# A change to a kernel

A Trainium2 kernel in raw Bass. Each change is traced through the code before it is run; then its result is given, and at the end why.

## The inputs

From the reference program:

~~~python
kernel_name = 'mk_sandwich_d1_jaxref_r8_37dac5'
~~~

The reference program's inputs, by name, type and shape:

~~~text
L0_attn_x: float32 [2, 1024, 128]
L0_attn_gamma_in: float32 [128]
L0_attn_Wq: float32 [128, 1024]
L0_attn_Wk: float32 [128, 1024]
L0_attn_Wv: float32 [128, 1024]
L0_attn_gnn_w: float32 [2, 64, 64]
L0_attn_gnn_b: float32 [2, 64]
L0_attn_lin_w: float32 [64, 64]
L0_attn_lin_b: float32 [64]
L0_attn_Wo: float32 [1024, 128]
L0_attn_gamma_out: float32 [128]
L0_ffn_wqkv: float32 [2, 128, 1536]
L0_ffn_q_scale: float32 [2, 64]
L0_ffn_k_scale: float32 [2, 64]
L0_ffn_wo: float32 [2, 512, 128]
L0_ffn_ln_g: float32 [2, 128]
L0_ffn_ln_b: float32 [2, 128]
L0_ffn_w1: float32 [2, 128, 682]
L0_ffn_b1: float32 [2, 682]
L0_ffn_w2: float32 [2, 341, 128]
L0_ffn_b2: float32 [2, 128]
~~~

## The kernel

This version passes the check below. Parts that the changes do not touch are left out, as marked.

~~~python
from contextlib import ExitStack
import numpy as np
import concourse.bass as bass
from concourse import mybir
F32 = mybir.dt.float32
F32R = mybir.dt.float32r
BF16 = mybir.dt.bfloat16
ACT = mybir.ActivationFunctionType
ALU = mybir.AluOpType
AX = mybir.AxisListType
P = 128
NB, NT, DM = 2, 1024, 128
NBLK = NT // P
HA, DH = 16, 64
HB = 8
INNER = HB * DH
HID = 341
# ... lines 18 to 20 left out
NH = NB * HA
NA = DEPTH * 16
NG = NA // 4
class Signal:
    def __init__(self, sem, events):
        self.sem = sem
        self.at = {key: i + 1 for i, key in enumerate(events)}
        self.n = 0
    def __getitem__(self, key):
        return self.sem, self.at.get(key, 0)
    def up(self, key):
        self.n += 1
        assert self.at[key] == self.n, (key, self.at[key], self.n)
        return self.sem
class Queue:
    def __init__(self, engine):
        self.e = engine
        self.met = {}
    def wait_ge(self, sem, value):
        if self.met.get(id(sem), 0) < value:
            self.met[id(sem)] = value
            self.e.wait_ge(sem, value)
class Steps:
    def __init__(self, sem):
        self.sem, self.n = sem, 0
    def up(self):
        self.n += 1
        return self.sem
    def now(self):
        return self.sem, self.n
def f32(ap):
    return ap.bitcast(F32)
def program(nc, I, OUT):
    with ExitStack() as ctx:
# ... lines 55 to 58 left out
        def sem(name):
            return ctx.enter_context(nc.semaphore(name))
        def signal(name, events):
            return Signal(sem(name), list(events))
# ... lines 63 to 65 left out
        def bank(k, n=1):
            return PS[:, k * 512:(k + n) * 512]
        x0 = sb(ctx, [P, 16, DM])
        identF = sb(ctx, [P, P])
        gam_in = sb(ctx, [P, 1])
        cm = sb(ctx, [P, 2, P])
        identR = sb(ctx, [P, P], F32R)
# ... lines 73 to 82 left out
        def sb1(shape, dt=F32):
            return sb(first, shape, dt)
        WqD = sb1([P, HA, DH])
        WkD = sb1([P, HA, DH])
        WV2 = sb1([P, HA, P])
        OF = [sb1([P, 8, P]) for _ in range(2)]
# ... lines 89 to 93 left out
        linb = sb1([DH, 1])
        gb = sb1([P, 2, DH])
# ... lines 96 to 115 stand in the diff
        Eh = sb1([P, EC], F32R)
        El = sb1([P, EC], F32R)
# ... lines 118 to 120 left out
        eD = [sb1([P, 8]) for _ in range(2)]
        RT = sb1([66, NT])
        RT2 = sb1([P, NT])
        gZ = [sb1([P, 4, 8]) for _ in range(2)]
# ... lines 125 to 144 left out
        KT = [tile(4 * (NT + DH)).rearrange("p (c n) -> p c n", c=4) for _ in range(NB)]
        QT = [tile(512).rearrange("p (c n) -> p c n", c=4) for _ in range(2)]
# ... lines 147 to 154 left out
        Z = [tile(8) for _ in range(2)]
# ... lines 156 to 177 left out
        NTL = len(tiles)
# ... lines 179 to 183 left out
        def due(k, o):
            q, r = divmod(k - 6, 4)
# ... lines 186 to 193 stand in the diff
        hops = [(t, k) for t in heads for k in (0, 2, 1, 3, 4, 5, 7, 9, 6, 8, 10, 11)]
        cores = [(a, j) for a in range(NA) for j in range(2)]
# ... lines 196 to 199 left out
        norms_ += [("mid", s, k) for k in (8, 10, 12, 14) for s in range(3)]
        norms_ += [("h", q) for q in range(5)] + [("h", 5), ("out", 4), ("h", 6), ("h", 7), ("out", 5), ("out", 6), ("out", 7)]
# ... lines 202 to 211 stand in the diff
        p_hop = signal("p_hop", hops)
        p_hopend = signal("p_hopend", halves)
        p_g2b = signal("p_g2b", heads)
        p_tT = signal("p_tT", halves)
        p_y = signal("p_y", halves)
# ... lines 217 to 225 stand in the diff
        a_ge1 = signal("a_ge1", halves)
        a_f2 = signal("a_f2", halves)
        a_g2 = signal("a_g2", halves)
        a_rt2 = signal("a_rt2", halves)
        a_ge2 = signal("a_ge2", heads)
        a_oft = signal("a_oft", halves)
# ... lines 232 to 238 stand in the diff
        d_nm = signal("d_nm", heads)
        d_ed = signal("d_ed", [(t, jb) for t in heads for jb in range(8)])
        d_el = signal("d_el", by_tile)
        d_ze = signal("d_ze", halves)
        d_deg = signal("d_deg", halves)
        d_pre = signal("d_pre", halves)
        d_o1 = signal("d_o1", halves)
        d_f2 = signal("d_f2", halves)
        d_gl = signal("d_gl", halves)
        d_p1 = signal("d_p1", heads)
        d_lin = signal("d_lin", ["LW", "LB", "ylin"])
        d_began = signal("d_began", range(2))
        d_y = signal("d_y", halves)
        d_var = signal("d_var", norms_)
        d_ln = signal("d_ln", norms_)
        d_res = signal("d_res", [("mid", k) for k in range(0, 16, 2)] + [("out", q) for q in range(4, 8)])
        w_half = signal("w_half", [0])
# ... lines 256 to 262 stand in the diff
        w_p2 = signal("w_p2", heads)
        fence = [Signal(sem("f_" + n), [0]) for n in ("pe", "dve", "act", "pool")]
# ... lines 265 to 303 left out
        w_tab = signal("w_tab", range(2))
        w_pw = signal("w_pw", blocks)
# ... lines 306 to 315 stand in the diff
        def x_ready(k0):
            return d_res["mid", k0 + 2]
# ... lines 318 to 335 left out
        def sync(e):
# ... lines 337 to 340 left out
            e.dma_start(identF[:], I["c_ident"]).then_inc(ld["id"], 16)
            e.dma_start(WqD[:], I["L0_attn_Wq"].rearrange("f (h d) -> f h d", h=HA)).then_inc(ld["wq"], 16)
            e.dma_start(WkD[:], I["L0_attn_Wk"].rearrange("f (h d) -> f h d", h=HA)).then_inc(ld["wk"], 16)
            e.dma_start(gam_in[:], I["L0_attn_gamma_in"].rearrange("(d a) -> d a", a=1)).then_inc(ld["gin"], 16)
            e.dma_start(Wv, I["L0_attn_Wv"]).then_inc(ld["wv"], 16)
            q.wait_ge(*d_zero["w0d"])
# ... lines 347 to 350 left out
            q.wait_ge(*d_zero["WG"])
# ... lines 352 to 359 left out
            for t in range(2):
                e.dma_start(gb[:, t, :], I["L0_attn_gnn_b"][t:t + 1, :].broadcast_to([P, DH])).then_inc(ld["gb"], 16)
# ... lines 362 to 367 stand in the diff
                e.dma_start(tab[:, f], I["c_rot"][f].rearrange("(k p) s d -> p k s d", p=P)).then_inc(ld["tab"], 16)
            for l in range(DEPTH):
                for s, name in enumerate(("L0_ffn_q_scale", "L0_ffn_k_scale")):
                    src = I[name][l:l + 1, :]
                    e.dma_start(qks[l][:, 0, s, :], src.broadcast_to([P, DH])).then_inc(ld[f"s{l}"], 16)
                    e.dma_start(qks[l][:, 1, s, 0:32], src[:, 32:64].broadcast_to([P, 32])).then_inc(ld[f"s{l}"], 16)
                    e.dma_start(qks[l][:, 1, s, 32:64], src[:, 0:32].broadcast_to([P, 32])).then_inc(ld[f"s{l}"], 16)
# ... lines 375 to 388 left out
                for f in range(2):
                    for c, n in CH:
                        src = I["L0_ffn_b1"][l, f * HID + c * P:f * HID + c * P + n].rearrange("(d a) -> d a", a=1)
                        e.dma_start(b1[l][0:n, 3 * f + c:3 * f + c + 1], src).then_inc(w, 16)
# ... lines 393 to 416 left out
        def tensor(e):
            q = Queue(e)
            def turn(g, b):
                q.wait_ge(ld["id"], 16)
# ... lines 421 to 426 left out
            def values():
                q.wait_ge(ld["wv"], 16)
                for g in range(2):
                    for r in range(4):
                        m = e.transpose(bank(4 + g)[:, r * P:(r + 1) * P], Wv[:, (4 * g + r) * P:(4 * g + r + 1) * P], identF[:])
                    m.then_inc(p_val.up(("T", g)), 1)
                q.wait_ge(*a_val["T", 1])
                q.wait_ge(ld["w0"], 32)
                for g in range(2):
# ... lines 436 to 438 left out
                    m.then_inc(p_val.up(("W", g)), 1)
            def linear(g, b):
# ... lines 441 to 444 left out
                elif g < 5:
# ... lines 446 to 449 left out
                    elif g > 1:
                        q.wait_ge(*a_lin[g - 2])
                    m = e.matmul(bank(b), LW[:], WO[0:DH, 4 * g - 4:4 * g, :], start=True, stop=True)
                else:
                    q.wait_ge(*d_vb[1, 1])
# ... lines 455 to 480 stand in the diff
                b, bk, w = t // HA, 6 + c, WR[t % RB]
                q.wait_ge(*d_turn[2 * b + c])
                q.wait_ge(*w_wr[t])
                if t == 0:
                    q.wait_ge(*a_val["W", c])
                elif t == 1:
                    q.wait_ge(*a_lin[3 - c])
                elif t == 2:
                    q.wait_ge(*d_o1[0, 1])
                else:
                    q.wait_ge(*d_y[t - 3, c])
                for k in range(4):
                    o = b * NT + (4 * c + k) * P
                    dst = bank(bk)[:, k * P:(k + 1) * P]
                    e.matmul(dst, xh[:, o:o + P], w[:, 0, :], start=True, stop=False)
                    e.matmul(dst, xh[:, o:o + P], w[:, 1, :], start=False, stop=False)
                    m = e.matmul(dst, xl[:, o:o + P], w[:, 0, :], start=False, stop=True)
                m.then_inc(p_pv.up((t, c)), 1)
            def smax(t, k):
                if t >= NH:
# ... lines 501 to 515 stand in the diff
                diag = c == ib // 4
                m = e.matmul(bank(b)[:, 0:hi - lo], Q1[r][:, ib * P:(ib + 1) * P], K1[r][:, lo:hi], start=True, stop=not diag)
# ... lines 518 to 552 stand in the diff
                m = e.matmul(b[:, 0:n], K2[r][:, jb * P:(jb + 1) * P], Q2[r][:, i0:i0 + n], start=False, stop=not diag)
                if diag:
                    m = e.matmul(b[:, 0:P], identB[:], cmB[:, 1, :], start=False, stop=True)
                m.then_inc(p_sc.up((t, k)), 1)
            def av(t, k):
                if t >= NH:
                    return
# ... lines 560 to 566 stand in the diff
                q.wait_ge(*d_vl[t, 1])
                dst = bank(4)[0:66, i0 - c * 512:512]
                e.matmul(dst, VH[r][:, jb, :], Eh[:, o:o + n], start=(jb == 0), stop=False)
                e.matmul(dst, VL[r][:, jb, :], Eh[:, o:o + n], start=False, stop=False)
                m = e.matmul(dst, VH[r][:, jb, :], El[:, o:o + n], start=False, stop=(jb == 4 * c + 3))
                if jb == 4 * c + 3:
                    m.then_inc(p_av.up((t, c)), 1)
            def graph1(t, c):
                if t >= NH:
                    return
                q.wait_ge(*a_rt[t, c])
# ... lines 578 to 591 left out
            def graph2(t, k):
                if not 0 <= t < NH:
                    return
# ... lines 595 to 601 stand in the diff
                e.matmul(dst, F2[:, jb, :], Eh[:, o:o + n], start=(jb == 0), stop=False)
                e.matmul(dst, F2[:, jb, :], El[:, o:o + n], start=False, stop=False).then_inc(p_hop.up((t, k)), 1)
                if jb == 4 * c + 3:
                    q.wait_ge(*d_gl[t, c])
                    for i in range(4):
                        m = e.matmul(bank(5)[:, i * P:(i + 1) * P], G2[:, 4 * c + i, :], identR[:], start=False, stop=(i == 3))
                    m.then_inc(p_hopend.up((t, c)), 1)
# ... lines 609 to 635 left out
                m.then_inc(p_y.up((t, c)), 1)
# ... lines 637 to 654 stand in the diff
                if t in (6, 7):
# ... lines 656 to 661 left out
                graph2(t - 1, 9)
# ... lines 663 to 708 left out
                av(t, 9)
# ... lines 710 to 727 stand in the diff
                graph2(t, 5)
                graph2(t, 7)
            q.wait_ge(*d_y[NH - 1, 1])
            e.transpose(bank(7)[:, 0:P], identF[:], identF[:]).then_inc(fence[0].up(0), 1)
# ... lines 732 to 756 left out
            def qkT(a, i):
# ... lines 758 to 761 left out
                src = qr[a % 2]
# ... lines 763 to 839 left out
            def gate(g, c, b=FB, free=None):
# ... lines 841 to 843 left out
                q.wait_ge(ld[f"w{l}_"], 192)
                e.matmul(bank(b)[0:n, :], w1[l][:, HID + c * P:HID + c * P + n], HF, start=True,
                         stop=True).then_inc(p_gate.up((g, c)), 1)
            def up(g, c, b=FB, free=None):
                l, n = g // 4, CH[c][1]
                q.wait_ge(*(free or fb_before(("up", g, c))))
                e.matmul(bank(b)[0:n, :], w1[l][:, c * P:c * P + n], HF, start=True, stop=True).then_inc(p_up.up((g, c)), 1)
# ... lines 851 to 912 left out
        def scalar(e):
            q = Queue(e)
            own = Steps(sem("s_act"))
            def turn(g):
# ... lines 917 to 919 left out
                e.activation(xh[:, g * 512:(g + 1) * 512], bank(b), ACT.Copy, scale=gam_in[:, 0:1]).then_inc(a_turn.up(g), 1)
            def values():
                for g in range(2):
                    q.wait_ge(*p_val["T", g])
                    e.copy(WvT[:, g * 512:(g + 1) * 512], bank(4 + g)).then_inc(a_val.up(("T", g)), 1)
                for g in range(2):
                    q.wait_ge(*p_val["W", g])
                    e.copy(WV2[:, 8 * g:8 * g + 8, DH:P], bank(6 + g).rearrange("p (h d) -> p h d", h=8)).then_inc(a_val.up(("W", g)), 1)
# ... lines 928 to 942 stand in the diff
                r = t % RB
                pv = bank(6 + c).rearrange("p (k d) -> p k d", k=4)
                ks = slice(4 * c, 4 * c + 4)
                q.wait_ge(*p_pv[t, c])
                q.wait_ge(*w_n2[t - RB, 1])
                q.wait_ge(*p_av[t - RB, 1])
# ... lines 949 to 959 stand in the diff
                c, jb, i0, n, o = tiles[k]
                b = bank(2 + k % 2)
                q.wait_ge(*p_sc[t, k])
                q.wait_ge(*(d_el[t, k - NS] if k >= NS else d_el[t - 1, k + NTL - NS]))
                q.wait_ge(*p_hop[t - 1, k])
                e.activation(Es[:, k % NS, 0:n], b[:, 0:n], ACT.Exp).then_inc(a_es.up((t, k)), 1)
                e.activation(Eh[:, o:o + n], b[:, 0:n], ACT.Exp).then_inc(a_eh.up((t, k)), 1)
            def av(t, c):
# ... lines 968 to 971 left out
                e.copy(RT[:, c * 512:(c + 1) * 512], bank(4)[0:66, :]).then_inc(a_rt.up((t, c)), 1)
            def feats(t, c):
# ... lines 974 to 981 left out
                e.copy(F2[:, ks, 0:DH], fF[u][:, ks, :]).then_inc(a_f2.up((t, c)), 1)
            def share(t, c):
# ... lines 984 to 988 left out
                e.copy(G2[:, ks, 0:DH], gf[:, ks, :]).then_inc(a_g2.up((t, c)), 1)
            def hopend(t, c):
# ... lines 991 to 994 left out
                e.copy(RT2[:, c * 512:(c + 1) * 512], bank(5)).then_inc(a_rt2.up((t, c)), 1)
# ... lines 996 to 1001 left out
            def tailT(t, c):
# ... lines 1003 to 1006 left out
                e.copy(OFT[:, c * 512:(c + 1) * 512], bank(6 + c)).then_inc(a_oft.up((t, c)), 1)
# ... lines 1008 to 1024 stand in the diff
                    turn(t - 4)
# ... lines 1026 to 1040 left out
                projv(t + 1, 0)
                av(t, 0)
                projv(t + 1, 1)
# ... lines 1044 to 1047 left out
                    linear(4, 6)
                scores(t, 9)
# ... lines 1050 to 1064 stand in the diff
            for f in fence:
                q.wait_ge(*f[0])
            def xT(g):
# ... lines 1068 to 1072 left out
                e.copy(HT[b][0:64, kb * P:kb * P + 512], bank(FB)[0:64, :])
                e.copy(HT[b][64:P, kb * P + 1:kb * P + 513], bank(FB)[64:P, :]).then_inc(a_xT.up(g), 1)
# ... lines 1075 to 1078 left out
            def values2(a):
# ... lines 1080 to 1084 left out
                e.copy(V[:, kb, :], bank(VB)).then_inc(a_vv.up(a), 1)
            def qkT(a, i):
# ... lines 1087 to 1091 left out
                dst = KT[b][:, :, DH + kb * P:DH + (kb + 1) * P] if i else QT[a % 2]
                e.copy(dst, bank(TB).rearrange("p (c n) -> p c n", c=4)).then_inc(a_qk.up((a, i)), 1)
            def exps(a):
# ... lines 1095 to 1097 left out
                for j in range(2):
# ... lines 1099 to 1101 left out
                    for c in range(4):
                        n = 4 * j + c
                        m = e.activation(E[u][:, n, :], bank(SB + j)[:, c * P:(c + 1) * P], ACT.Exp, bias=nmx[u][:, n:n + 1],
                                         scale=sc8[w][:, n:n + 1], accum_out=Z[u][:, n:n + 1])
# ... lines 1106 to 1114 left out
            def outT(a):
# ... lines 1116 to 1119 left out
                e.copy(OT, bank(OB)).then_inc(a_oT.up(a), 1)
            def shift(g, b=FB):
                q.wait_ge(*p_sh[g])
                q.wait_ge(*p_hT[g - 1])
                e.copy(H[:, :, 64:P], bank(b)[:, 0:256].rearrange("p (r d) -> p r d", r=4)).then_inc(a_sh.up(g), 1)
            def hT(g):
# ... lines 1126 to 1128 left out
                q.wait_ge(ld[f"w{l}_"], 192)
                e.activation(HF, bank(FB), ACT.Identity, bias=lnp[l][:, 1:2], scale=lnp[l][:, 0:1]).then_inc(a_hf.up(g), 1)
# ... lines 1131 to 1182 left out
        def gpsimd(e):
            q = Queue(e)
            own = Steps(sem("s_pool"))
# ... lines 1186 to 1188 left out
            def widen(t):
                if t >= NH:
# ... lines 1191 to 1202 stand in the diff
                q.wait_ge(*own.now())
                for i in range(2):
                    m = e.tensor_tensor(dst[1][i], src[i], dst[0][i].bitcast(F32), ALU.subtract)
                m.then_inc(w_wd.up(t), 1)
                q.wait_ge(ld["wv2"], 16)
                q.wait_ge(*a_val["W", 1])
                q.wait_ge(*p_pv[t - 2, 1])
# ... lines 1210 to 1222 stand in the diff
                ks = slice(4 * c, 4 * c + 4)
                q.wait_ge(*d_ze[t, c])
# ... lines 1225 to 1227 left out
                e.tensor_tensor(t1[:, ks, :], vW[t % RB][:, ks, :], gZ[t % 2][:, 1, ks].unsqueeze(2).broadcast_to([P, 4, DH]),
                                ALU.mult).then_inc(w_n2.up((t, c)), 1)
            def feats(t, c):
# ... lines 1231 to 1235 left out
                e.tensor_tensor(gf[:, ks, :], fF[u][:, ks, :], gZ[u][:, 1, ks].unsqueeze(2).broadcast_to([P, 4, DH]),
                                ALU.mult).then_inc(w_gf.up((t, c)), 1)
            def graph2b(t):
# ... lines 1239 to 1243 left out
                e.tensor_tensor(fF[u][:], fF[u][:], gb[:, 1:2, :].broadcast_to([P, 8, DH]), ALU.add).then_inc(w_fb.up(t), 1)
                q.wait_ge(*d_p1[t])
# ... lines 1246 to 1248 left out
            q.wait_ge(*w_half[0])
            power(("in", 0), 0, 4)
# ... lines 1251 to 1271 stand in the diff
                graph1(t, 1)
                widen(t + 3)
# ... lines 1274 to 1277 left out
            def part(l, f, s):
                q.wait_ge(ld["tab"], 32)
                q.wait_ge(ld[f"s{l}"], 96)
                m = e.tensor_tensor(tabl[l][:, f, :, s, :], tab[:, f, :, s, :], qks[l][:, f, s:s + 1, :].broadcast_to([P, 8, DH]), ALU.mult)
                if f and s:
                    m.then_inc(w_tab.up(l), 1)
# ... lines 1284 to 1316 left out
        def vector(e):
            q = Queue(e)
            own = Steps(sem("s_dve"))
            def ln_stats(key, src, a, z, twice=False):
                for k in range(a, z):
                    m = e.bn_stats(st6[:, k, :], src[:, k, :])
                m.then_inc(own.up(), 1)
                q.wait_ge(*own.now())
                for k in range(a, z):
                    m = e.bn_aggr(mv[:, k, :], st6[:, k, :])
                m.then_inc(own.up(), 1)
                q.wait_ge(*own.now())
                e.tensor_scalar(rs[:, a:z], mv[:, a:z, 1], 1.0 + EPS if twice else 1.0, EPS * EPS if twice else EPS,
                                ALU.mult, ALU.add).then_inc(d_var.up(key), 1)
# ... lines 1331 to 1339 left out
            def turn(g, b):
                sl = slice(g * 512, (g + 1) * 512)
                q.wait_ge(*a_turn[g])
                q.wait_ge(ld["gin"], 16)
                e.scalar_tensor_tensor(xl[:, sl], bank(b), gam_in[:, 0:1], f32(xh[:, sl]), ALU.mult,
                                       ALU.subtract).then_inc(d_turn.up(g), 1)
            def linear(g, b):
                q.wait_ge(*p_lin[g])
                if g == 0:
                    q.wait_ge(ld["lb"], 16)
                    q.wait_ge(*d_zero["lw"])
                    e.tensor_copy(LW[:, DH:P], bank(b)[0:DH, 0:DH]).then_inc(d_lin.up("LW"), 1)
                    e.tensor_copy(LBc[:], linb[:].broadcast_to([DH, P])).then_inc(d_lin.up("LB"), 1)
                else:
                    e.tensor_copy(ylin[:], bank(b)[:, 0:P]).then_inc(d_lin.up("ylin"), 1)
                    q.wait_ge(*d_lin["ylin"])
                    began(0)
# ... lines 1357 to 1375 stand in the diff
                r, ks = t % RB, slice(4 * c, 4 * c + 4)
                pv = bank(6 + c).rearrange("p (k d) -> p k d", k=4)
                q.wait_ge(*a_v[t, c])
                q.wait_ge(ld["gb"], 32)
                q.wait_ge(*d_pre[t - RB, 1])
                e.tensor_tensor(VL[r][:, ks, 0:DH], pv[:, :, 0:DH], f32(VH[r][:, ks, 0:DH]), ALU.subtract).then_inc(d_vl.up((t, c)), 1)
                e.tensor_tensor(vB[r][:, ks, :], pv[:, :, 0:DH], gb[:, 0:1, :].broadcast_to([P, 4, DH]), ALU.add).then_inc(d_vb.up((t, c)), 1)
            def smax(t, k):
                if t >= NH:
                    return
                ib, c = UNITS[k]
# ... lines 1387 to 1403 stand in the diff
                c, jb, i0, n, o = tiles[k]
                q.wait_ge(*a_es[t, k])
                if jb >= 4 * c:
                    q.wait_ge(*d_deg[t - 2, 1])
                    q.wait_ge(*(d_ed[t, jb - 1] if jb else d_ed[t - 1, 7]))
                    e.scalar_tensor_tensor(dscr[:], Es[:, k % NS, 0:P], 1.0, identF[:], ALU.mult, ALU.mult,
                                           accum_out=eD[t % 2][:, jb:jb + 1]).then_inc(d_ed.up((t, jb)), 1)
                q.wait_ge(*a_eh[t, k])
                e.tensor_tensor(El[:, o:o + n], Es[:, k % NS, 0:n], f32(Eh[:, o:o + n]), ALU.subtract).then_inc(d_el.up((t, k)), 1)
            def graph1(t, c):
# ... lines 1414 to 1426 left out
                q.wait_ge(*d_p1[t - 2])
                e.tensor_tensor(two(g[:, 1, ks]), z, ed, ALU.subtract).then_inc(d_ze.up((t, c)), 1)
                e.scalar_tensor_tensor(two(g[:, 3, ks]), z, 2.0, ed, ALU.mult, ALU.subtract).then_inc(own.up(), 1)
                deg = own.now()
                e.reciprocal(two(g[:, 2, ks]), z).then_inc(own.up(), 1)
# ... lines 1432 to 1435 left out
                e.tensor_tensor(four(t1[:, ks, :]), four(t1[:, ks, :]), pv[:, :, :, DH:P], ALU.add).then_inc(own.up(), 1)
                q.wait_ge(*own.now())
                q.wait_ge(*d_deg[t, c])
                e.tensor_tensor(t1[:, ks, :], t1[:, ks, :], g[:, 3, ks].unsqueeze(2).broadcast_to([P, 4, DH]),
                                ALU.mult).then_inc(own.up(), 1)
                q.wait_ge(*own.now())
# ... lines 1442 to 1445 left out
                e.tensor_tensor(four(OF[u][:, ks, 0:DH]), pv[:, :, :, 0:DH], four(g[:, 2, ks].unsqueeze(2).broadcast_to([P, 4, DH])),
                                ALU.mult).then_inc(d_o1.up((t, c)), 1)
            def feats(t, c):
# ... lines 1449 to 1452 left out
                e.tensor_tensor(F2[:, ks, DH:P], fF[t % 2][:, ks, :], f32(F2[:, ks, 0:DH]), ALU.subtract).then_inc(d_f2.up((t, c)), 1)
            def share(t, c):
# ... lines 1455 to 1459 left out
                e.tensor_tensor(G2[:, ks, DH:P], gf[:, ks, :], f32(G2[:, ks, 0:DH]), ALU.subtract).then_inc(d_gl.up((t, c)), 1)
            def graph2b(t):
# ... lines 1462 to 1465 left out
                e.tensor_tensor(t3[:], bank(5).rearrange("p (k d) -> p k d", k=8), gZ[t % 2][:, 3, :].unsqueeze(2).broadcast_to([P, 8, DH]),
                                ALU.mult).then_inc(d_p1.up(t), 1)
# ... lines 1468 to 1475 left out
            def onward(k0, s):
                key, z = ("mid", s, k0), k0 + 2
                if s == 0:
# ... lines 1479 to 1483 left out
                    e.tensor_tensor(Y[:, k0:z, :], Y[:, k0:z, :], gam_out[:].unsqueeze(1).broadcast_to([P, 2, DM]), ALU.mult).then_inc(own.up(), 1)
# ... lines 1485 to 1496 left out
            e.memset(w0d[:], 0.0).then_inc(d_zero.up("w0d"), 1)
            e.memset(WG[:], 0.0).then_inc(d_zero.up("WG"), 1)
            e.memset(ini[:, 0, :], 0.0)
            e.memset(ini[:, 1, :], 1.0).then_inc(own.up(), 1)
            q.wait_ge(*own.now())
# ... lines 1502 to 1509 stand in the diff
            turn(0, 0)
            turn(1, 1)
            q.wait_ge(ld["id"], 16)
            q.wait_ge(ld["cm"], 16)
# ... lines 1514 to 1529 stand in the diff
                if t in (6, 7):
# ... lines 1531 to 1567 left out
                scores(t, 11)
# ... lines 1569 to 1580 stand in the diff
                q.wait_ge(*f[0])
# ... lines 1582 to 1605 left out
            def norms(a):
# ... lines 1607 to 1613 left out
                e.tensor_tensor(kr, kr, ss[w][:, 8:16].unsqueeze(2).broadcast_to([P, 8, DH]), ALU.mult).then_inc(d_kn.up(a), 1)
                e.tensor_scalar(sc8[w].rearrange("p (j c) -> p c j", j=2), ss[w][:, 0:8].rearrange("p (c j) -> p c j", j=2),
                                8.0, None, ALU.mult).then_inc(d_sc8.up(a), 1)
            def softmax(a):
# ... lines 1618 to 1620 left out
                for j in range(2):
# ... lines 1622 to 1624 left out
                    e.tensor_reduce(nmx[u][:, n4], bank(SB + j).rearrange("p (c n) -> p c n", c=4), AX.X, ALU.max,
                                    negate=True).then_inc(own.up(), 1)
                    q.wait_ge(*own.now())
                    q.wait_ge(*d_sc8[a])
                    e.tensor_tensor(nmx[u][:, n4], nmx[u][:, n4], sc8[w][:, n4], ALU.mult).then_inc(d_mn.up((a, j)), 1)
            def normalise(a):
# ... lines 1631 to 1633 left out
                for j in range(2):
                    n4 = slice(4 * j, 4 * j + 4)
                    q.wait_ge(*a_ex[a, j])
                    e.reciprocal(rZ[u][:, n4], Z[u][:, n4]).then_inc(own.up(), 1)
                    q.wait_ge(*own.now())
                    e.tensor_tensor(E[u][:, n4, :], E[u][:, n4, :], rZ[u][:, n4].unsqueeze(2).broadcast_to([P, 4, P]),
                                    ALU.mult).then_inc(d_en.up((a, j)), 1)
# ... lines 1641 to 1654 left out
            def up(g, c, b=FB):
                l, n = g // 4, CH[c][1]
                q.wait_ge(*p_up[g, c])
                q.wait_ge(*a_ge[g])
                q.wait_ge(*p_dn[g - 1])
                q.wait_ge(*d_fz["PT"])
                q.wait_ge(ld[f"w{l}_"], 192)
                e.scalar_tensor_tensor(PT[0:n, c, :], bank(b)[0:n, :], b1[l][0:n, c:c + 1], GP[0:n, c, :],
                                       ALU.add, ALU.mult).then_inc(d_up.up((g, c)), 1)
# ... lines 1664 to 1732 left out
def constants():
# ... lines 1734 to 1753 left out
    sc = base[None, :].astype(np.float64) ** power[:, None].astype(np.float64)
    sc = np.concatenate([sc, sc], -1)
# ... lines 1756 to 1759 left out
def kernel(**inputs):
# ... lines 1761 to 1765 left out
    I = {k: nc.dram_tensor("in_" + k, a.shape, mybir.dt.from_np(a.dtype), kind="ExternalInput").ap() for k, a in arrays.items()}
# ... lines 1767 to 1770 left out
~~~

## The check

Each version is built for the chip and then run in the instruction-level simulator with its race detector on. The run must end, and the outputs must be finite and agree with the reference within bounds. A version can fail by a data race, a semaphore race, a deadlock, NaN or inf, wrong values, a read of memory that it has not written, or a refusal by the build. The simulator fills memory that was never written with NaN and refuses most reads of bytes that still belong to an earlier tile.

## Change 1, to the kernel above

~~~diff
--- before.py
+++ after.py
@@ -96,20 +96,21 @@
         cmB = sb1([P, 2, P], BF16)
         ini = sb1([P, 2, 66])
         RB = 2
-        K2 = [sb1([66, NT], F32R) for _ in range(RB)]
+        K2 = [sb1([65, NT], F32R) for _ in range(RB)]
         VH = [sb1([P, 8, 66], F32R) for _ in range(RB)]
         VL = [sb1([P, 8, 66], F32R) for _ in range(RB)]
-        NM = sb1([P, 8, 66], F32R)
+        MR = sb1([8, P], F32R)
+        qsc = sb1([P, 1])
         LW = sb1([DH, P])
         LBc = sb1([DH, P])
         ylin = sb1([P, P])
         xh, xl = sb1([P, 2048], F32R), sb1([P, 2048], F32R)
         Q1 = [sb1([P, NT], F32R) for _ in range(RB)]
         K1 = [sb1([P, NT], F32R) for _ in range(RB)]
-        Q2 = [sb1([66, NT], F32R) for _ in range(RB)]
+        Q2 = [sb1([65, NT], F32R) for _ in range(RB)]
         vB = [sb1([P, 8, DH]) for _ in range(RB)]
         vW = [sb1([P, 8, DH]) for _ in range(RB)]
-        WD = [sb1([P, 2, 2, P], F32R) for _ in range(2)]
+        WD = [sb1([P, 2, P], F32R) for _ in range(2)]
         WR = [sb1([P, 2, P], F32R) for _ in range(2)]
         nm = [sb1([P, 2, 8]) for _ in range(2)]
         EC = 4608
@@ -186,8 +187,6 @@
             q -= o // 4
             return [q] if k < NA and r == o % 4 and 0 <= q < NG else []
         heads = range(NH)
-        projs = [(0, "q", 0), (0, "k", 0), (0, "q", 1), (0, "k", 1), (1, "k", 0), (1, "q", 0), (1, "k", 1), (1, "q", 1)]
-        projs += [(t, w, c) for t in range(2, NH) for w in "qk" for c in range(2)]
         halves = [(t, c) for t in heads for c in range(2)]
         by_tile = [(t, k) for t in heads for k in range(NTL)]
         maxes = [(t, k) for t in heads for k in (range(NTL) if t == 0 else (0, 1, 2, 3, 4, 5, 6, 7, 8, 9, 11, 10))]
@@ -202,10 +201,10 @@
         p_turn = signal("p_turn", range(4))
         p_val = signal("p_val", [("T", 0), ("T", 1), ("W", 0), ("W", 1)])
         p_lin = signal("p_lin", range(6))
-        p_proj = signal("p_proj", projs)
+        p_proj = signal("p_proj", halves)
         p_pv = signal("p_pv", halves)
         p_max = signal("p_max", maxes)
-        p_row = signal("p_row", halves)
+        p_row = signal("p_row", heads)
         p_sc = signal("p_sc", by_tile)
         p_av = signal("p_av", halves)
         p_g1 = signal("p_g1", halves)
@@ -217,9 +216,9 @@
         a_turn = signal("a_turn", range(4))
         a_val = signal("a_val", [("T", 0), ("T", 1), ("W", 0), ("W", 1)])
         a_lin = signal("a_lin", range(1, 5))
-        a_hi = signal("a_hi", projs)
+        a_hi = signal("a_hi", halves)
         a_v = signal("a_v", halves)
-        a_row = signal("a_row", halves)
+        a_row = signal("a_row", heads)
         a_es = signal("a_es", by_tile)
         a_eh = signal("a_eh", by_tile)
         a_rt = signal("a_rt", halves)
@@ -232,7 +231,7 @@
         d_zero = signal("d_zero", ["w0d", "WG", "ini", "lw"])
         d_ident = signal("d_ident", ["R", "B", "cm"])
         d_turn = signal("d_turn", range(4))
-        d_low = signal("d_low", projs)
+        d_low = signal("d_low", halves)
         d_vl = signal("d_vl", halves)
         d_vb = signal("d_vb", halves)
         d_max = signal("d_max", maxes)
@@ -256,7 +255,6 @@
         w_rs = signal("w_rs", norms_)
         w_wd = signal("w_wd", heads)
         w_wr = signal("w_wr", heads)
-        w_q2 = signal("w_q2", halves)
         w_n2 = signal("w_n2", halves)
         w_gf = signal("w_gf", halves)
         w_fb = signal("w_fb", heads)
@@ -306,10 +304,19 @@
         w_sh = signal("w_sh", groups)
         s_out = sem("s_out")
         s_vs = [sem(f"vs{i}") for i in range(4)]
+        s_apart = sem("s_apart")
+        s_twice = sem("s_twice")
+        s_row = sem("s_row")
         ld = {n: sem("l_" + n) for n in ("xa", "xb", "xc", "id", "wq", "wk", "gin", "wv", "w0", "wv2", "cm", "wg", "ww1",
                                          "wo", "lw", "lb", "gb", "wqkv0", "wqkv1", "gout", "tab", "s0", "s1", "band", "shm",
                                          "wo0", "wo1", "w0_", "w1_")}
         ld_x = [(ld["xa"], 16), (ld["xb"], 16), (ld["xc"], 16), (ld["xc"], 16)]
+        def apart(t, c):
+            return s_apart, 32 * (2 * t + c + 1)
+        def twice(t, c):
+            return s_twice, 32 * (2 * t + c + 1)
+        def row_ready(t):
+            return s_row, 16 * (t + 1)
         def vs_ready(a):
             i = a % 4
             return s_vs[i], 16 * sum(1 if b % 8 == 7 else 2 for b in range(i, a + 1, 4))
@@ -362,6 +369,32 @@
             e.dma_start(wqkv0, I["L0_ffn_wqkv"][0]).then_inc(ld["wqkv0"], 16)
             e.dma_start(gam_out[:], I["L0_attn_gamma_out"].rearrange("(a d) -> a d", a=1).broadcast_to([P, DM])).then_inc(ld["gout"], 16)
             e.dma_start(x0[:, 8:16, :], x_tiles[:, 8:16, :]).then_inc(ld["xc"], 16)
+            def part(t):
+                r = t % RB
+                for c in range(2):
+                    sl = slice(c * 512, (c + 1) * 512)
+                    q.wait_ge(*a_hi[t, c])
+                    e.dma_start(f32(Q2[r][0:64, sl]), f32(K1[r][64:128, sl])).then_inc(s_apart, 16)
+                    q.wait_ge(*d_low[t, c])
+                    e.dma_start(f32(K2[r][0:64, sl]), f32(Q1[r][0:64, sl])).then_inc(s_apart, 16)
+            def double(t):
+                r = t % RB
+                for c in range(2):
+                    sl = slice(c * 512, (c + 1) * 512)
+                    q.wait_ge(*apart(t, c))
+                    e.dma_start(f32(K1[r][64:128, sl]), f32(K1[r][0:64, sl])).then_inc(s_twice, 16)
+                    e.dma_start(f32(Q1[r][0:64, sl]), f32(Q2[r][0:64, sl])).then_inc(s_twice, 16)
+            def mrow(t):
+                q.wait_ge(*a_row[t])
+                e.dma_start(f32(Q2[t % RB][64:65, :]).rearrange("a (k p) -> a k p", k=8), f32(MR[:])).then_inc(s_row, 16)
+            part(0)
+            double(0)
+            for t in range(NH):
+                if t + 1 < NH:
+                    part(t + 1)
+                mrow(t)
+                if t + 1 < NH:
+                    double(t + 1)
             for f in fence:
                 q.wait_ge(*f[0])
             for f in range(2):
@@ -455,26 +488,20 @@
                     for h in range(HA):
                         m = e.matmul(bank(b)[:, 0:P], LBc[:], WO[0:DH, h, :], start=(h == 0), stop=(h == HA - 1))
                 m.then_inc(p_lin.up(g), 1)
-            def proj(t, which, c, b):
-                if t >= NH:
-                    return
-                i = "kq".index(which)
+            def proj(t, c, b):
+                if t >= NH:
+                    return
                 x0_, x1_ = t // HA * NT + c * 512, t // HA * NT + (c + 1) * 512
                 q.wait_ge(*d_turn[2 * (t // HA) + c])
                 q.wait_ge(*w_wd[t])
-                if t == 0:
-                    if b > 3:
-                        q.wait_ge(*a_val["T", b - 4])
-                elif t == 1:
-                    q.wait_ge(*d_low[[(0, "q", 0), (0, "k", 0), (0, "q", 1), (0, "k", 1)][b - 2]])
-                elif which == "q":
+                if t == 1:
+                    q.wait_ge(*a_val["T", c])
+                elif t:
                     q.wait_ge(*a_eh[t - 2, 10 + c])
-                else:
-                    q.wait_ge(*d_max[t - 1, 10 + c])
-                e.matmul(bank(b), WD[t % RB][:, 0, i, :], xh[:, x0_:x1_], start=True, stop=False)
-                e.matmul(bank(b), WD[t % RB][:, 1, i, :], xh[:, x0_:x1_], start=False, stop=False)
-                e.matmul(bank(b), WD[t % RB][:, 0, i, :], xl[:, x0_:x1_], start=False,
-                         stop=True).then_inc(p_proj.up((t, which, c)), 1)
+                W = WD[t % RB]
+                e.matmul(bank(b), W[:, 0, :], xh[:, x0_:x1_], start=True, stop=False)
+                e.matmul(bank(b), W[:, 1, :], xh[:, x0_:x1_], start=False, stop=False)
+                e.matmul(bank(b), W[:, 0, :], xl[:, x0_:x1_], start=False, stop=True).then_inc(p_proj.up((t, c)), 1)
             def projv(t, c):
                 if t >= NH:
                     return
@@ -501,15 +528,12 @@
                     return
                 ib, c = UNITS[k]
                 r, b = t % RB, k % 2
-                q.wait_ge(*d_low[t, "q", 1])
-                q.wait_ge(*a_hi[t, "k", 1])
+                q.wait_ge(*twice(t, 1))
                 q.wait_ge(*d_ident["cm"])
                 if k >= 2:
                     q.wait_ge(*d_max[t, k - 2])
-                elif t >= 2:
-                    q.wait_ge(*d_low[t, "k", k])
-                elif t == 1:
-                    q.wait_ge(*d_max[0, 10 + k])
+                elif t:
+                    q.wait_ge(*d_max[t - 1, 10 + k])
                 else:
                     q.wait_ge(*d_turn[k])
                 lo, hi = c * 512, min((ib + 1) * P, (c + 1) * 512)
@@ -518,35 +542,26 @@
                 if diag:
                     m = e.matmul(bank(b)[:, hi - lo - P:hi - lo], identB[:], cmB[:, 0, :], start=False, stop=True)
                 m.then_inc(p_max.up((t, k)), 1)
-            def mrow(t, c):
+            def mrow(t):
                 if t >= NH:
                     return
                 q.wait_ge(*d_nm[t])
-                q.wait_ge(*d_ident["R"])
-                if c:
-                    q.wait_ge(*a_row[t, 0])
-                elif t:
-                    q.wait_ge(*a_rt[t - 1, 1])
-                else:
-                    q.wait_ge(*d_low[1, "k", 1])
-                for k in range(4):
-                    m = e.matmul(bank(4)[0:66, k * P:(k + 1) * P], NM[:, 4 * c + k, :], identR[:], start=True, stop=True)
-                m.then_inc(p_row.up((t, c)), 1)
+                q.wait_ge(ld["id"], 16)
+                q.wait_ge(*(a_rt[t - 1, 1] if t else d_low[1, 0]))
+                e.matmul(bank(4)[0:8, 0:P], nm[t % 2][:, 0, :], identF[:], start=True, stop=True).then_inc(p_row.up(t), 1)
             def scores(t, k):
                 if t >= NH:
                     return
                 r = t % RB
                 c, jb, i0, n, o = tiles[k]
-                q.wait_ge(*a_row[t, 1])
-                q.wait_ge(*w_q2[t, 1])
-                q.wait_ge(*d_low[t, "q", 1])
-                q.wait_ge(*d_low[t, "k", 1])
+                q.wait_ge(*row_ready(t))
+                q.wait_ge(*twice(t, 1))
                 if k >= 2:
                     q.wait_ge(*a_eh[t, k - 2])
                 elif t:
-                    q.wait_ge(*(d_low[t + 1, "q", k] if t + 1 < NH else a_eh[t - 1, 10 + k]))
+                    q.wait_ge(*(d_low[t + 1, k] if t + 1 < NH else a_eh[t - 1, 10 + k]))
                 else:
-                    q.wait_ge(*d_low[1, "kq"[k], 0])
+                    q.wait_ge(*d_low[0, k])
                 b = bank(2 + k % 2)
                 diag = jb >= 4 * c
                 e.matmul(b[:, 0:n], K1[r][:, jb * P:(jb + 1) * P], Q1[r][:, i0:i0 + n], start=True, stop=False)
@@ -560,7 +575,7 @@
                 r = t % RB
                 c, jb, i0, n, o = tiles[k]
                 if k == 0:
-                    q.wait_ge(*a_row[t, 1])
+                    q.wait_ge(*a_row[t])
                 if k == 4:
                     q.wait_ge(*a_rt[t, 0])
                 q.wait_ge(*d_el[t, k])
@@ -595,7 +610,7 @@
                 c, jb, i0, n, o = tiles[k]
                 q.wait_ge(*d_f2[t, jb // 4])
                 if k == 0:
-                    q.wait_ge(*(d_p1[t - 1] if t else d_low[1, "q", 1]))
+                    q.wait_ge(*(d_p1[t - 1] if t else d_low[1, 1]))
                 if k == 4:
                     q.wait_ge(*a_rt2[t, 0])
                 dst = bank(5)[:, i0 - c * 512:512]
@@ -637,18 +652,15 @@
             turn(0, 0)
             turn(1, 1)
             values()
-            proj(0, "q", 0, 2)
-            proj(0, "k", 0, 3)
-            proj(0, "q", 1, 4)
-            proj(0, "k", 1, 5)
+            for c in range(2):
+                proj(0, c, 2 + c)
+            for c in range(2):
+                proj(1, c, 4 + c)
+            for c in range(2):
+                projv(0, c)
             for k in range(NTL):
                 smax(0, k)
-                if k in (1, 3):
-                    projv(0, k // 2)
-                if k in (5, 6, 7, 8):
-                    proj(1, ("q", "k")[k % 2], (k - 5) // 2, k - 3)
-            mrow(0, 0)
-            mrow(0, 1)
+            mrow(0)
             for t in range(NH + 2):
                 smax(t + 1, 0)
                 scores(t, 0)
@@ -710,18 +722,15 @@
                 smax(t + 1, 11)
                 smax(t + 1, 10)
                 av(t, 7)
-                proj(t + 2, "q", 0, 2)
+                proj(t + 2, 0, 2)
                 av(t, 8)
+                proj(t + 2, 1, 3)
                 av(t, 10)
                 av(t, 11)
-                proj(t + 2, "q", 1, 3)
-                proj(t + 2, "k", 0, 0)
-                mrow(t + 1, 0)
+                graph2(t, 0)
+                mrow(t + 1)
                 graph1(t, 1)
-                proj(t + 2, "k", 1, 1)
-                graph2(t, 0)
                 graph2(t, 2)
-                mrow(t + 1, 1)
                 graph2(t, 1)
                 graph2(t, 3)
                 graph2(t, 4)
@@ -928,15 +937,13 @@
             def linear(g, b):
                 q.wait_ge(*p_lin[g])
                 e.copy(WO[DH:P, 4 * g - 4:4 * g, :], bank(b)[DH:P].rearrange("p (h d) -> p h d", h=4)).then_inc(a_lin.up(g), 1)
-            def proj(t, which, c, b):
-                if t >= NH:
-                    return
-                r = t % RB
-                T1, sc = (K1[r], 1.0) if which == "k" else (Q1[r], 0.125)
-                q.wait_ge(*p_proj[t, which, c])
+            def proj(t, c, b):
+                if t >= NH:
+                    return
+                q.wait_ge(*p_proj[t, c])
                 q.wait_ge(*p_sc[t - RB, NTL - 1])
                 q.wait_ge(*d_zero["ini"])
-                e.activation(T1[:, c * 512:(c + 1) * 512], bank(b), ACT.Copy, scale=sc).then_inc(a_hi.up((t, which, c)), 1)
+                e.activation(K1[t % RB][:, c * 512:(c + 1) * 512], bank(b), ACT.Copy, scale=qsc[:, 0:1]).then_inc(a_hi.up((t, c)), 1)
             def projv(t, c):
                 if t >= NH:
                     return
@@ -949,11 +956,13 @@
                 q.wait_ge(*d_zero["ini"])
                 e.copy(vW[r][:, ks, :], pv[:, :, DH:P])
                 e.copy(VH[r][:, ks, 0:DH], pv[:, :, 0:DH]).then_inc(a_v.up((t, c)), 1)
-            def mrow(t, c):
-                if t >= NH:
-                    return
-                q.wait_ge(*p_row[t, c])
-                e.copy(Q2[t % RB][64:66, c * 512:(c + 1) * 512], bank(4)[64:66, :]).then_inc(a_row.up((t, c)), 1)
+            def mrow(t):
+                if t >= NH:
+                    return
+                q.wait_ge(*p_row[t])
+                if t:
+                    q.wait_ge(*row_ready(t - 1))
+                e.copy(MR[:], bank(4)[0:8, 0:P]).then_inc(a_row.up(t), 1)
             def scores(t, k):
                 if t >= NH:
                     return
@@ -1008,17 +1017,13 @@
             turn(0)
             turn(1)
             values()
-            proj(0, "q", 0, 2)
-            proj(0, "k", 0, 3)
-            proj(0, "q", 1, 4)
-            proj(0, "k", 1, 5)
-            for k in range(NTL):
-                if k in (1, 3):
-                    projv(0, k // 2)
-                if k in (5, 6, 7, 8):
-                    proj(1, ("q", "k")[k % 2], (k - 5) // 2, k - 3)
-            mrow(0, 0)
-            mrow(0, 1)
+            for c in range(2):
+                proj(0, c, 2 + c)
+            for c in range(2):
+                proj(1, c, 4 + c)
+            for c in range(2):
+                projv(0, c)
+            mrow(0)
             for t in range(NH + 2):
                 scores(t, 0)
                 if t in (6, 7):
@@ -1050,15 +1055,12 @@
                 scores(t, 10)
                 scores(t, 11)
                 feats(t, 0)
-                proj(t + 2, "q", 0, 2)
+                proj(t + 2, 0, 2)
+                proj(t + 2, 1, 3)
                 av(t, 1)
-                proj(t + 2, "q", 1, 3)
-                proj(t + 2, "k", 0, 0)
+                mrow(t + 1)
                 share(t, 0)
                 gelu2(t - 1)
-                mrow(t + 1, 0)
-                proj(t + 2, "k", 1, 1)
-                mrow(t + 1, 1)
                 hopend(t, 0)
                 feats(t, 1)
             e.copy(fsc[:, 0:1], identF[:, 0:1]).then_inc(fence[2].up(0), 1)
@@ -1191,12 +1193,12 @@
                     return
                 h = t % HA
                 D, R = WD[t % 2], WR[t % 2]
-                src = [W[:, h:h + 1, :].broadcast_to([P, 2, DH]) for W in (WkD, WqD)]
-                dst = [[D[:, s, i, :].rearrange("p (a d) -> p a d", a=2) for i in range(2)] for s in range(2)]
+                src = [W[:, h, :] for W in (WkD, WqD)]
+                dst = [[D[:, s, i * DH:(i + 1) * DH] for i in range(2)] for s in range(2)]
                 q.wait_ge(ld["wq"], 16)
                 q.wait_ge(ld["wk"], 16)
                 if t >= 2:
-                    q.wait_ge(*p_proj[t - 2, "q" if t == 3 else "k", 1])
+                    q.wait_ge(*p_proj[t - 2, 1])
                 for i in range(2):
                     m = e.tensor_copy(dst[0][i], src[i])
                 m.then_inc(own.up(), 1)
@@ -1210,13 +1212,6 @@
                 e.tensor_copy(R[:, 0], WV2[:, h, :]).then_inc(own.up(), 1)
                 q.wait_ge(*own.now())
                 e.tensor_tensor(R[:, 1], WV2[:, h, :], R[:, 0].bitcast(F32), ALU.subtract).then_inc(w_wr.up(t), 1)
-            def upper(t, c):
-                if t >= NH:
-                    return
-                q.wait_ge(*a_hi[t, "q", 1])
-                q.wait_ge(*p_sc[t - RB, NTL - 1])
-                sl = slice(c * 512, (c + 1) * 512)
-                e.tensor_copy(Q2[t % RB][0:64, sl], f32(Q1[t % RB][0:64, sl])).then_inc(w_q2.up((t, c)), 1)
             def graph1(t, c):
                 if t >= NH:
                     return
@@ -1251,21 +1246,13 @@
             power(("in", 4), 4, 8)
             widen(0)
             widen(1)
-            upper(0, 0)
-            upper(0, 1)
-            upper(1, 0)
-            upper(1, 1)
             widen(2)
             for t in range(NH + 2):
-                if t > 0:
-                    upper(t + 1, 0)
                 if 2 <= t < 6:
                     power(("in", 4 + 2 * t), 4 + 2 * t, 6 + 2 * t)
                 if 18 <= t < 30:
                     k0 = 2 * ((t - 18) % 4)
                     power(("mid", (t - 18) // 4, k0), k0, k0 + 2)
-                if t > 0:
-                    upper(t + 1, 1)
                 graph1(t, 0)
                 graph2b(t - 1)
                 feats(t, 0)
@@ -1357,19 +1344,14 @@
             def began(b):
                 q.wait_ge(*d_turn[2 * b + 1])
                 e.tensor_copy(Y[:, 8 * b:8 * b + 8, :], ylin[:].unsqueeze(1).broadcast_to([P, 8, P])).then_inc(d_began.up(b), 1)
-            def lower(t, which, c, b):
-                if t >= NH:
-                    return
-                r = t % RB
-                sl = slice(c * 512, (c + 1) * 512)
-                q.wait_ge(*a_hi[t, which, c])
+            def lower(t, c, b):
+                if t >= NH:
+                    return
+                r, sl = t % RB, slice(c * 512, (c + 1) * 512)
+                q.wait_ge(*a_hi[t, c])
                 q.wait_ge(*p_sc[t - RB, NTL - 1])
-                if which == "k":
-                    m = e.tensor_tensor(K2[r][0:64, sl], bank(b)[0:64, :], f32(K1[r][0:64, sl]), ALU.subtract)
-                else:
-                    m = e.scalar_tensor_tensor(Q1[r][64:128, sl], bank(b)[64:128, :], 0.125, f32(Q1[r][64:128, sl]),
-                                               ALU.mult, ALU.subtract)
-                m.then_inc(d_low.up((t, which, c)), 1)
+                e.scalar_tensor_tensor(Q1[r][:, sl], bank(b), qsc[:, 0:1], f32(K1[r][:, sl]), ALU.mult,
+                                       ALU.subtract).then_inc(d_low.up((t, c)), 1)
             def projv(t, c):
                 if t >= NH:
                     return
@@ -1387,17 +1369,12 @@
                 n = nm[t % 2]
                 lo, hi = c * 512, min((ib + 1) * P, (c + 1) * 512)
                 q.wait_ge(*p_max[t, k])
-                q.wait_ge(*d_nm[t - 2])
+                q.wait_ge(*p_row[t - 2])
                 e.tensor_reduce(n[:, c, ib:ib + 1], bank(k % 2)[:, 0:hi - lo], AX.X, ALU.max, negate=True).then_inc(d_max.up((t, k)), 1)
                 if k != maxes[NTL * t + NTL - 1][1]:
                     return
                 q.wait_ge(*d_max[t, k])
-                q.wait_ge(*p_row[t - 1, 1])
-                e.tensor_tensor(n[:, 0, 4:8], n[:, 0, 4:8], n[:, 1, 4:8], ALU.min).then_inc(own.up(), 1)
-                q.wait_ge(*own.now())
-                e.tensor_copy(NM[:, :, 64], n[:, 0, :]).then_inc(own.up(), 1)
-                q.wait_ge(*own.now())
-                e.tensor_tensor(NM[:, :, 65], n[:, 0, :], f32(NM[:, :, 64]), ALU.subtract).then_inc(d_nm.up(t), 1)
+                e.tensor_tensor(n[:, 0, 4:8], n[:, 0, 4:8], n[:, 1, 4:8], ALU.min).then_inc(d_nm.up(t), 1)
             def scores(t, k):
                 if t >= NH:
                     return
@@ -1502,8 +1479,9 @@
             for i in range(RB):
                 e.tensor_copy(VL[i][:, :, 64:66], ini[:, 0:1, 0:2].broadcast_to([P, 8, 2]))
                 e.tensor_copy(VH[i][:, :, 64:66], ini[:, 1:2, 0:2].broadcast_to([P, 8, 2]))
-                e.tensor_copy(K2[i][64:66, :], ini[64:66, 1, 0:1].broadcast_to([2, NT]))
-            e.tensor_copy(NM[:, :, 0:64], ini[:, 0:1, 0:64].broadcast_to([P, 8, 64])).then_inc(d_zero.up("ini"), 1)
+                e.tensor_copy(K2[i][64:65, :], ini[64:65, 1, 0:1].broadcast_to([1, NT]))
+            e.memset(qsc[0:64, :], 1.0)
+            e.memset(qsc[64:P, :], 0.125).then_inc(d_zero.up("ini"), 1)
             e.memset(LW[:], 0.0).then_inc(d_zero.up("lw"), 1)
             normed(0, 4)
             normed(4, 4)
@@ -1514,16 +1492,14 @@
             e.tensor_copy(identR[:], identF[:]).then_inc(d_ident.up("R"), 1)
             e.tensor_copy(identB[:], identF[:]).then_inc(d_ident.up("B"), 1)
             e.tensor_copy(cmB[:], cm[:]).then_inc(d_ident.up("cm"), 1)
-            lower(0, "q", 0, 2)
-            lower(0, "k", 0, 3)
-            lower(0, "q", 1, 4)
-            lower(0, "k", 1, 5)
+            for c in range(2):
+                lower(0, c, 2 + c)
+            for c in range(2):
+                lower(1, c, 4 + c)
+            for c in range(2):
+                projv(0, c)
             for k in range(NTL):
                 smax(0, k)
-                if k in (1, 3):
-                    projv(0, k // 2)
-                if k in (5, 6, 7, 8):
-                    lower(1, ("q", "k")[k % 2], (k - 5) // 2, k - 3)
             for t in range(NH + 2):
                 smax(t + 1, 0)
                 scores(t, 0)
@@ -1569,12 +1545,10 @@
                 smax(t + 1, 11)
                 smax(t + 1, 10)
                 feats(t, 0)
-                lower(t + 2, "q", 0, 2)
-                lower(t + 2, "q", 1, 3)
+                lower(t + 2, 0, 2)
+                lower(t + 2, 1, 3)
                 share(t, 0)
-                lower(t + 2, "k", 0, 0)
                 graph1(t, 1)
-                lower(t + 2, "k", 1, 1)
                 feats(t, 1)
             e.tensor_copy(fsc[:, 2:3], identF[:, 0:1]).then_inc(fence[1].up(0), 1)
             for f in fence:
~~~

### Trace

1. The diff in order.
- Allocation: `K2` and `Q2` go from 66 to 65 partitions. `NM` goes, `MR` [8,128] and `qsc` [128,1] arrive, and `WD` is halved.
- Signals: `p_proj`, `a_hi` and `d_low` are keyed by halves. `p_row` and `a_row` are keyed by heads. `w_q2` goes.
- New semaphores are `s_apart`, `s_twice` and `s_row`, with thresholds 32·(2t+c+1), 32·(2t+c+1) and 16·(t+1).
- Sync queue: `part`, `double` and `mrow` are DMAs among K1, Q1, K2, Q2 and MR.
- PE: one packed `proj` in banks 2/3 (4/5 for head 1), new waits in `smax` and `scores`, and `mrow` as one matmul into bank 4.
- ACT: `proj` writes K1 with scale `qsc`, and `mrow` writes MR.
- Pool: `widen` writes packed weights, and `upper` goes.
- DVE: `lower` writes all of Q1, `smax` ends at `nm`, and `qsc` is initialised.

2. Do the shrunk buffers keep their rows? K2 row 64 is written by `e.tensor_copy(K2[i][64:65, :], ...)`. Q2 row 64 comes from the `mrow` DMA. K2/Q2 rows 0..63 come from `part`. The scores matmul uses all 65 rows, so every row has a writer. SBUF use shrinks in `WD` and `NM`, so no space sum is needed.

3. Is the arithmetic the same? `src` is (Wk, Wq), so output partitions 0:64 are k and 64:128 are q. `qsc` is 1.0 and 0.125 on those ranges. ACT leaves K1 = [k_hi; q_hi], and DVE leaves Q1 = [k_lo; q_lo]. `part` copies q_hi to Q2[0:64] and k_lo to K2[0:64]. `double` copies k_hi to K1[64:128] and q_hi to Q1[0:64]. K1·Q1 is then k_hi·(q_hi+q_lo) and K2·Q2 adds k_lo·q_hi plus the maximum row. The values agree. The row now holds one rounded part of the maximum, but the same shift enters every term of a query's column, so normalisation removes it.

4. Is `qsc` written before use? Both memsets precede `d_zero["ini"]`, and ACT `proj` waits for that. DVE `lower` waits for `a_hi`, which follows it. The DVE memsets share one queue, with the increment on the second. This closes.

5. Are the new PE operands legal? `bank(4)[0:8, 0:P]` takes lhsT `nm[t % 2][:, 0, :]`, [128,8], and fp32 `identF`, giving eight partitions by 128 columns. Columns 0:4 of `nm[:,0]` come from c=0, and 4:8 have been merged by `ALU.min`. `d_nm[t]` orders the read, and `p_row[t - 2]` protects reuse of `nm`. The row DMA regards one partition as (1,8,128) against a source (8,128). The element counts are equal at 1024, and the destination's later dims stay inside one partition. The printed lines do not settle whether the builder accepts the different ranks.

6. Bank reuse in the prologue. proj(0,c) uses banks 2/3. scores(0,k) waits `d_low[0, k]`, after both ACT and DVE have read them. proj(1,c) uses 4/5 after `a_val["T", c]`. mrow(0) waits `d_low[1, 0]` for bank 4, and graph2 waits `d_low[1, 1]` for bank 5. In the loop, proj(t+2,c) waits `a_eh[t, 10+c]`, and scores(t+1,k) waits `d_low[t+2, k]`. In `smax`, banks 0/1 at k<2 wait `d_max[t-1, 10+k]`. All close.

7. Does the sync queue deadlock? Its order is part(0), double(0), part(1), mrow(0), double(1), part(2), mrow(1). ACT issues proj(0) and proj(1) before mrow(0), so part(1) is fed. PE smax(0) needs `twice(0,1)`=64, which double(0) supplies. mrow(0) then follows d_nm[0]. smax(1,0) needs double(1), issued after mrow(0), whose PE instruction precedes the loop. For a middle head, proj(t+2) precedes mrow(t+1) on PE and ACT, and p_sc[t,11] precedes both. For the last head, part(32) is skipped by `t + 1 < NH`. No cycle appears.

8. Does reuse of K1/Q1/Q2/K2 hold? ACT and DVE wait `p_sc[t - RB, NTL - 1]`, after the earlier smax reads on PE. `part` follows a_hi or d_low and inherits that. The Q2 row DMA for t follows smax(t), itself later than scores of t−2. MR reuse waits `row_ready(t - 1)`=16t.

9. Can each DMA threshold be met only by its own increments?
- `s_row`: DMA t is issued after a_row[t], and ACT waited for row t−1 before that. Only one is in flight, so this closes.
- `s_twice`: consumers wait only `twice(t, 1)`, 64(t+1), the full total of double(t). double(t+1) is issued after a_row[t], which is downstream of smax(t) having passed that wait. This closes too.
- `s_apart`: part(0) issues four DMAs, c=0 twice then c=1 twice, each +16 on `s_apart`. Nothing between them waits for `s_apart`. Then double(0), c=0, executes `q.wait_ge(*apart(t, c))` with threshold 32, while 64 increments may be outstanding.

10. Can the value 32 arrive without both c=0 copies? `a_hi[0,1]` and `d_low[0,1]` order only the issue of the c=1 copies on compute work, not on completion of the c=0 DMAs. The Trainium skill, under DMA bandwidth and descriptors, says that completion is not FIFO per issuing engine, and that two in-flight DMAs sharing a semaphore can pass an intermediate threshold through the later one's increments. Thus 32 can be formed by both c=1 copies, or by mixtures of all four.

11. What does the passed wait release? `K1[r][64:128, sl] <- K1[r][0:64, sl]` for c=0 overwrites q_hi that, where the packets concerned are not on one ring, the first part DMA may still be reading. `Q1[0:64] <- Q2[0:64]` may read Q2 before it lands. The same recurs at head t: base 64t, wait 64t+32, and 64t+64 possible. At t=31 the wait is 2016 with 2048 reachable. The c=1 wait at 64(t+1) is a full total and is sound. The visible load waits of the base (`gb` 32, `s{l}` 96, `w` 192) take whole totals, so this partial wait is of a new kind.

12. Weighing. Data layout, bank reuse and queue order hold. The rank of the row DMA leaves a small doubt about the build. The ambiguous threshold is in the program structure on every head and is first met at double(0), before any score. The unordered read of Q2 is its consequence, so a data race report is the second possibility. The forecast is a semaphore race on `s_apart` at threshold 32.

Verdict before the run: it fails with a semaphore race (chance of passing: 14 in 100).

### Result

The version failed with a semaphore race.

~~~text
SemaphoreRace: SP (I-87) waits for semaphore $210 s_apart >= 32, which can be met by SP (I-79) (incremented it to 16), SP (I-81) (incremented it to 32) and also by SP (I-83) (incremented it to 48), SP (I-85) (incremented it to 64): on hardware the wait may pass after either.
~~~

## Trying a fix

Steps 9 and 10 found it: the wait of I-87 for `s_apart >= 32` can also be met by the c=1 copies I-83 and I-85. The repair must wait only for a head's full total, `apart(t, 1)`, before either half is doubled. This needs no further semaphore.

~~~diff
--- before.py
+++ after.py
@@ -382,5 +382,5 @@
                 for c in range(2):
                     sl = slice(c * 512, (c + 1) * 512)
-                    q.wait_ge(*apart(t, c))
+                    q.wait_ge(*apart(t, 1))
                     e.dma_start(f32(K1[r][64:128, sl]), f32(K1[r][0:64, sl])).then_inc(s_twice, 16)
                     e.dma_start(f32(Q1[r][0:64, sl]), f32(Q2[r][0:64, sl])).then_inc(s_twice, 16)
~~~

For head t the wait becomes 64(t+1), the sum of every `s_apart` increment issued so far. `part(t + 1)` is issued only after that wait, so no later increment can stand in. All four copies are already issued, hence no deadlock. `s_twice` is waited for only at full totals, and `s_row` advances behind an ACT wait. The remaining risk is a second race or a wrong value in the new packing that the first report hid. Chance of passing: 85 in 100.

The patched version passed the check.

The run confirms that the wait at the full total ends the race and that no further fault shows in the check; the patched version was not run on a chip. The patch cures the fault but adds more order than needed: doubling of half 0 now also waits for half 1's copies, an overlap given up. "must wait only for a head's full total" is too strong: one semaphore per half would also do.

## Why change 1 failed

A count on a semaphore that several DMAs share identifies the completion of the ones it counts only when every other increment is ordered after the wait or after the counted increments. By the DMA page of the Trainium skill, completion is not FIFO per issuing engine, and a later DMA's increments can fill an earlier one's count.

Before the change no DMA stood here. ACT, DVE and Pool instructions wrote these rows, and `a_hi`, `d_low` and `w_q2` each rose by one per instruction of a single engine.

By that page a chip is exposed too: `double` may copy `Q2[r][0:64, sl]` before it lands or, where the packets concerned are not on one ring, overwrite `K1[r][64:128, sl]` while it is still being read. On hardware this was not run.

The trace in hindsight. The forecast was right, and for the reported cause. Steps 9 and 10 decided it. Step 9's clearing of `s_twice` and `s_row` also holds, and the patched version passed with both unchanged. Step 5 left open how the builder treats the differing ranks of the row DMA; the failing version ran far enough to be judged, and the patched version keeps that DMA and passes, so the doubt is settled for build and simulator. The data race ranked second in step 12 would follow from the same wait, and the full total removes it.

To carry over. When several DMAs in flight increment one semaphore, compare each wait's threshold with the total of all increments that may already be issued at that wait, leaving out those that are ordered after the increments the wait counts. A threshold below that total does not identify which copies landed, even when one queue issued them in order.
